# A change to a kernel

A Trainium2 kernel in raw Bass. Each change is traced through the code before it is run; then its result is given, and at the end why.

## The inputs

From the reference program:

~~~python
kernel_name = 'mk_pixart_resid_d4_seqx_r8_2682c3'
~~~

The reference program's inputs, by name, type and shape:

~~~text
x: float32 [2, 512, 128]
ctx_1024: float32 [2, 77, 128]
cond_1024: float32 [2, 128]
mask_BxS_bf0: bool [2, 512]
mask_BxS2_bf0: bool [2, 77]
L0_xcond_W_att: float32 [256, 128]
L0_xcond_V_att: float32 [128, 1]
L0_xcond_Wi: float32 [256, 384]
L0_xcond_Uh: float32 [128, 384]
L0_xcond_b: float32 [384]
L0_ffn_ws1: float32 [128, 128]
L0_ffn_bs1: float32 [128]
L0_ffn_ws2: float32 [128, 128]
L0_ffn_bs2: float32 [128]
L0_ffn_We1: float32 [31, 128, 128]
L0_ffn_Be1: float32 [31, 128]
L0_ffn_We2: float32 [31, 128, 128]
L0_ffn_Be2: float32 [31, 128]
L0_ffn_Wr: float32 [128, 31]
L0_ffn_br: float32 [31]
L1_xcond_n1_w: float32 [6, 256, 128]
L1_xcond_n1_b: float32 [6, 256]
L1_xcond_n2_w: float32 [6, 256, 128]
L1_xcond_n2_b: float32 [6, 256]
L1_xcond_n3_w: float32 [6, 256, 128]
L1_xcond_n3_b: float32 [6, 256]
L1_xcond_qkv_w: float32 [6, 384, 128]
L1_xcond_so_w: float32 [6, 128, 128]
L1_xcond_cq_w: float32 [6, 128, 128]
L1_xcond_ck_w: float32 [6, 128, 128]
L1_xcond_cv_w: float32 [6, 128, 128]
L1_xcond_co_w: float32 [6, 128, 128]
L1_xcond_f1_w: float32 [6, 512, 128]
L1_xcond_f1_b: float32 [6, 512]
L1_xcond_f2_w: float32 [6, 128, 512]
L1_xcond_f2_b: float32 [6, 128]
L1_ffn_w1: float32 [512, 128]
L1_ffn_b1: float32 [512]
L1_ffn_w2: float32 [128, 512]
L1_ffn_b2: float32 [128]
L2_xcond_q_mu: float32 [1, 1, 128]
L2_xcond_q_logsig: float32 [1, 1, 128]
L2_xcond_lnkv_g: float32 [128]
L2_xcond_lnkv_b: float32 [128]
L2_xcond_lnq_g: float32 [128]
L2_xcond_lnq_b: float32 [128]
L2_xcond_lnm_g: float32 [128]
L2_xcond_lnm_b: float32 [128]
L2_xcond_lnp_g: float32 [128]
L2_xcond_lnp_b: float32 [128]
L2_xcond_wk: float32 [128, 128]
L2_xcond_bk: float32 [128]
L2_xcond_wv: float32 [128, 128]
L2_xcond_bv: float32 [128]
L2_xcond_wq: float32 [128, 128]
L2_xcond_bq: float32 [128]
L2_xcond_wu: float32 [128, 128]
L2_xcond_bu: float32 [128]
L2_xcond_w1: float32 [128, 128]
L2_xcond_b1: float32 [128]
L2_xcond_w2: float32 [128, 128]
L2_xcond_b2: float32 [128]
L2_ffn_gate_w: float32 [128, 64]
L2_ffn_shared_gate_w: float32 [128, 1]
L2_ffn_shared_gate_up_w: float32 [128, 512]
L2_ffn_shared_down_w: float32 [256, 128]
L2_ffn_expert_gate_up_w: float32 [64, 128, 128]
L2_ffn_expert_down_w: float32 [64, 64, 128]
L3_xcond_attn1_wq: float32 [128, 1024]
L3_xcond_attn1_wk: float32 [128, 1024]
L3_xcond_attn1_wv: float32 [128, 1024]
L3_xcond_attn1_wo: float32 [1024, 128]
L3_xcond_attn1_bo: float32 [128]
L3_xcond_attn2_wq: float32 [128, 1024]
L3_xcond_attn2_wk: float32 [128, 1024]
L3_xcond_attn2_wv: float32 [128, 1024]
L3_xcond_attn2_wo: float32 [1024, 128]
L3_xcond_attn2_bo: float32 [128]
L3_xcond_ff_w1: float32 [128, 1024]
L3_xcond_ff_b1: float32 [1024]
L3_xcond_ff_w2: float32 [512, 128]
L3_xcond_ff_b2: float32 [128]
L3_xcond_norm1_w: float32 [128, 256]
L3_xcond_norm1_b: float32 [256]
L3_xcond_norm2_w: float32 [128, 256]
L3_xcond_norm2_b: float32 [256]
L3_xcond_norm3_w: float32 [128, 256]
L3_xcond_norm3_b: float32 [256]
L3_ffn_gate_w: float32 [8, 128]
L3_ffn_gate_b: float32 [8]
L3_ffn_w1: float32 [8, 128, 512]
L3_ffn_b1: float32 [8, 512]
L3_ffn_w2: float32 [8, 512, 128]
L3_ffn_b2: float32 [8, 128]
~~~

## The kernel

This version passes the check below. Parts that the changes do not touch are left out, as marked.

~~~python
import math
from collections import namedtuple
from contextlib import ExitStack, contextmanager
import numpy as np
import concourse.bass as bass
from concourse import mybir
F32 = mybir.dt.float32
BF16 = mybir.dt.bfloat16
U8 = mybir.dt.uint8
ALU = mybir.AluOpType
ACT = mybir.ActivationFunctionType
AX = mybir.AxisListType
P = 128
B, T, D = 2, 512, 128
NT = B * T // P
TPB = T // P
S = 77
EPS = 1e-5
GSTEP = 4
# ... lines 20 to 26 stand in the diff
         ("cq", 128), ("cqs", 128), ("ck", 128), ("cks", 128), ("cv", 128), ("co", 512), ("f1", 512), ("f2", 512)]
SLOT = [("q_mu", 1), ("q_ls", 1), ("lnkv_g", 1), ("lnkv_b", 1), ("lnq_g", 1), ("lnq_b", 1), ("lnm_g", 1),
        ("lnm_b", 1), ("bk", 1), ("bv", 1), ("bq", 1), ("b1", 1),
# ... lines 30 to 32 left out
ROWS = [("br0", 31), ("f_b1", 512), ("f_b2", 128), ("bu", 128), ("s_b2", 128), ("lnp_g", 128), ("lnp_b", 128),
        ("xcls", 256), ("bo1", 128), ("bo2", 128), ("ffb2", 128), ("gb3", 8), ("l1f2b", 6 * 128)]
def offsets(layout):
    out, at = {}, 0
# ... lines 37 to 40 left out
def part(tile, layout, name):
    at, n = offsets(layout)[0][name]
    return tile[:, at:at + n]
@contextmanager
def stage(nc, names):
# ... lines 46 to 55 left out
def sbuf(ctx, nc, name, shape, dt=F32):
    return ctx.enter_context(nc.sbuf_tensor(nc.get_next_instruction_name() + name, shape, dt))
def layer_norm(nc, k, src, outT, scale=None, shift=None, keep=None):
# ... lines 59 to 74 left out
        def _(e):
            e.wait_ge(s.var, 1)
            e.tensor_tensor(k.rstd[:], k.var[:], k.mhalf[:], ALU.pow).then_inc(s.rstd, 1)
        @block.tensor
        def _(e):
            for i in range(NT):
                e.wait_ge(s.norm, i + 1)
                e.transpose(k.ps[:, i // TPB, (i % TPB) * P:(i % TPB + 1) * P], xh[:, i, :], k.ident).then_inc(s.turned, 1)
# ... lines 83 to 94 left out
        def _(e):
            for i in range(NT):
                e.transpose(k.ps[:, i // TPB, (i % TPB) * P:(i % TPB + 1) * P], tileT(i), k.ident).then_inc(s.turned, 1)
        @block.vector
        def _(e):
            for b in range(B):
                e.wait_ge(s.turned, TPB * (b + 1))
                e.tensor_tensor(acc[:, TPB * b:TPB * (b + 1), :], acc[:, TPB * b:TPB * (b + 1), :],
                                k.ps[:, b, :].rearrange("p (i d) -> p i d", d=D), ALU.add).then_inc(s.added, 1)
# ... lines 104 to 106 left out
        def _(e):
            for n in range(3):
                for c in range(2):
                    mm = e.matmul(k.ps[:, 0, 4 * n + 2 * c:4 * n + 2 * c + 2], w[n][:, c * P:(c + 1) * P], k.condT,
                                  start=(n == 0 and c == 0), stop=True, skip_group_check=True)
            mm.then_inc(s.made, 1)
# ... lines 113 to 119 left out
def recurrence(nc, k, small, nT, hist):
    g_ = lambda n: part(small, SMALL, n)
    w_h, w_e, v_rep, encT = g_("w_att_h"), g_("w_att_e"), g_("v_rep"), g_("ctxT")
    wi_x, wi_c, uh = g_("wi_x"), g_("wi_c"), g_("uh")
    with ExitStack() as ctx:
# ... lines 125 to 131 left out
        h, total, inv, rh, tr, tz, hh, z, zc, zh, m = (v2[n] for n in "h total inv rh tr tz hh z zc zh m".split())
        rec, pre = v3["rec"], v3["pre"]
        att, sco, rec_r, rec_zh = (k.ps[:, n, :] for n in range(4))
        R, Z, H = 1, 0, 2
# ... lines 136 to 202 left out
                e.tensor_copy(h[:], g_("h0")).then_inc(s.h_ready, 1)
                e.tensor_copy(zh[:], g_("h0")).then_inc(s.zh_ready, 1)
# ... lines 205 to 251 left out
def router(nc, k, nT, wr, E, top, gates, bias=None, normed=False, capacity=None, gate_col=None):
    W = wr.shape[1]
# ... lines 254 to 260 left out
        wide = lambda v: v.unsqueeze(2).to_broadcast([P, NT, E])
# ... lines 262 to 279 left out
            def _(e):
                e.wait_ge(s.step, 4)
                e.activation(lg[:], lg[:], ACT.Exp).then_inc(s.exps, 1)
# ... lines 283 to 399 left out
def gated_experts(nc, k, nT, acc, gates, blocks):
    with ExitStack() as ctx:
# ... lines 402 to 408 left out
        with stage(nc, "load0 load1 gate up act hidden down summed") as (block, s):
# ... lines 410 to 419 left out
            def _(e):
                with e.Fori(0, NPAIR // 2) as turn:
                    for u in range(2):
# ... lines 423 to 427 left out
                        for b in range(B):
                            e.wait_ge(s.hidden, 4 * turn + 2 * u + b + 1)
                            e.wait_ge(s.summed, 32 * turn + 16 * u + 8 * b + 8)
                            for i in range(TPB * b, TPB * (b + 1)):
                                for x in range(2):
                                    mm = e.matmul(tile(down[x], i), hid[u][64 * x:64 * x + 64, i * P:(i + 1) * P],
                                                  w[u][64 * x:64 * x + 64, 2 * P:3 * P], start=(i % TPB == 0), stop=True,
                                                  skip_group_check=True)
# ... lines 436 to 444 left out
            def _(e):
                for i in range(16):
                    e.memset(lead[:, i:i + 1], 0.0).then_inc(s.summed, 1)
                with e.Fori(0, NPAIR // 2) as turn:
                    for u in range(2):
                        for b in range(B):
                            e.wait_ge(s.act, 4 * turn + 2 * u + b + 1)
                            e.wait_ge(s.up, 4 * turn + 2 * u + b + 1)
                            e.tensor_tensor(hid[u][:, b * T:(b + 1) * T], sil[:, b * T:(b + 1) * T], up[:, b, :],
                                            ALU.mult).then_inc(s.hidden, 1)
                        for b in range(B):
                            e.wait_ge(s.down, 4 * turn + 2 * u + b + 1)
                            for x in range(2):
                                for i in range(TPB * b, TPB * (b + 1)):
                                    e.wait_ge(s.summed, 32 * turn + 16 * u + 8 * b + 4 * x + i % TPB + (13 if x else 5))
                                    e.scalar_tensor_tensor(acc[:, i, :], tile(down[x], i),
# ... lines 461 to 481 stand in the diff
                    e.matmul(k.ps[:, 2 * (n % 2) + 1, 0:m], ws, src[:, c:c + m], start=True, stop=True).then_inc(s.made, 1)
                for n, (srcT, rows, _) in enumerate(vparts):
                    if n >= 4:
                        e.wait_ge(s.vkept, n - 3)
# ... lines 486 to 492 stand in the diff
                    rotate(e, flat[j][:, c:c + m], k.ps[:, 2 * (n % 2), 0:m], k.ps[:, 2 * (n % 2) + 1, 0:m],
# ... lines 494 to 618 stand in the diff
        @block.tensor
        def _(e):
            for i in range(NT):
                for c in range(n_c):
                    mm = e.matmul(k.ps[:, i // TPB, (i % TPB) * P:(i % TPB + 1) * P], src[c][:, i * P:(i + 1) * P], w[c],
                                  start=(i % TPB == 0 and c == 0), stop=(c == n_c - 1), skip_group_check=True)
                if i % TPB == TPB - 1:
                    mm.then_inc(s.made, 1)
        @block.vector
        def _(e):
            for b in range(B):
                a = acc[:, TPB * b:TPB * (b + 1), :]
                e.wait_ge(s.made, b + 1)
                e.tensor_tensor(a, a, k.ps[:, b, :].rearrange("p (i d) -> p i d", d=D), ALU.add).then_inc(s.summed, 1)
            if rows is not None:
                for b in range(B):
                    a = acc[:, TPB * b:TPB * (b + 1), :]
                    e.wait_ge(s.summed, b + 1)
                    e.tensor_tensor(a, a, rows.unsqueeze(1).to_broadcast([P, TPB, D]), ALU.add).then_inc(s.summed, 1)
def hidden_layer(nc, k, w, bias, nT, out, func):
    units = [(c, b) for c in range(len(w)) for b in range(B)]
    with stage(nc, "made kept") as (block, s):
        @block.tensor
        def _(e):
            for n, (c, b) in enumerate(units):
                if n >= 8:
                    e.wait_ge(s.kept, n - 7)
                e.matmul(k.ps[:, n % 8, :], w[c], nT[:, b * T:(b + 1) * T], start=True, stop=True).then_inc(s.made, 1)
        @block.scalar
        def _(e):
# ... lines 649 to 666 stand in the diff
            @block.sync
# ... lines 668 to 694 stand in the diff
        vctx = [(ctxT[:, b * S:(b + 1) * S], S, V[0:S, b, :, 0:8]) for b in range(B)]
        keys = [[(b * T + i * P, P, TPB * b + i) for i in range(TPB)] for b in range(B)]
        ckeys = [[(b * S, S, b)] for b in range(B)]
        lo = lambda n, c: (W(n)[:, c * P:(c + 1) * P])
        inv_sqrt = 1.0 / math.sqrt(8.0)
        with nc.Fori(0, 6) as layer:
            with stage(nc, "load") as (block, s):
                @block.sync
                def _(e):
                    e.dma_start(w[:], layers[layer]).then_inc(s.load, 16)
                    e.dma_start(f2b[:], rows[layer].to_broadcast([P, D])).then_inc(s.load, 16)
                    e.wait_ge(s.load, 32)
# ... lines 707 to 722 stand in the diff
                hid = sbuf(c2, nc, "hid", [P, 4, B * T])
                hidden_layer(nc, k, [lo("f1", c) for c in range(4)], [W("f1b")[:, c:c + 1] for c in range(4)], nT,
                             [hid[:, c, :] for c in range(4)], ACT.Gelu)
                project_out(nc, k, [lo("f2", c) for c in range(4)], [hid[:, c, :] for c in range(4)], z, f2b[:])
def add_stream(nc, x, z):
    with stage(nc, "added") as (block, s):
        @block.vector
        def _(e):
            e.tensor_tensor(x[:], x[:], z[:], ALU.add).then_inc(s.added, 1)
ROUND = 12582912.0
F1 = 512
def quantized_net(nc, k, x, w1T, w2T, rows):
    b1, b2 = part(rows, ROWS, "f_b1"), part(rows, ROWS, "f_b2")
    with ExitStack() as ctx:
# ... lines 737 to 752 left out
        sc = sbuf(ctx, nc, "sc", [P, NT])
        back = sbuf(ctx, nc, "back", [P, NT])
        identb = sbuf(ctx, nc, "identb", [P, P], BF16)
        psb = k.psb
        with stage(nc, "load abs total step") as (block, s):
            @block.sync
            def _(e):
                e.dma_start(w1[:], w1T).then_inc(s.load, 16)
                e.dma_start(w2[:], w2T).then_inc(s.load, 16)
            @block.tensor
            def _(e):
                e.wait_ge(s.abs, 2)
                e.matmul(k.ps[:, 0, 0:2], k.ones, wsum[:], start=True, stop=True).then_inc(s.total, 1)
# ... lines 766 to 786 left out
                def _(e):
                    for i in range(NT):
                        if i:
                            e.wait_ge(s.sq, i)
                        e.activation(sq[:, 0:width], src[:, i, :], ACT.Square, accum_out=ms[:, i:i + 1]).then_inc(s.sq, 1)
                @block.gpsimd
                def _(e):
                    e.wait_ge(s.eps, 1)
                    e.tensor_tensor(k.rstd[:], k.var[:], k.mhalf[:], ALU.pow).then_inc(s.rstd, 1)
# ... lines 796 to 820 left out
            def _(e):
                e.tensor_copy(xr[:], k.xh[:]).then_inc(s.copied, 1)
# ... lines 823 to 843 left out
            def _(e):
                for i in range(NT):
                    e.wait_ge(s.made, i + 1)
                    e.scalar_tensor_tensor(hid[:, i, :], k.ps[:, 2 + i % 6, :], back[:, i:i + 1], b1, ALU.mult,
                                           ALU.add).then_inc(s.scaled, 1)
# ... lines 849 to 866 left out
            def _(e):
                for n, (c, b) in enumerate(units):
                    e.wait_ge(s.turned, n + 1)
                    e.activation(hqT[:, c, b * T:(b + 1) * T], psb[:, n % 4, 0:T], ACT.Copy).then_inc(s.kept, 1)
# ... lines 871 to 878 left out
def slots(nc, k, small, x, noise_T, ctx_tok, weights, rows):
    R = lambda n: part(rows, ROWS, n)
    with ExitStack() as ctx:
        w = sbuf(ctx, nc, "w", [P, sum(n for _, n in SLOT)])
        W = lambda n: part(w, SLOT, n)
# ... lines 884 to 896 left out
        at = sbuf(ctx, nc, "at", [P, B, T])
# ... lines 898 to 906 left out
            def _(e):
                e.dma_start(w[:], weights).then_inc(s.load, 16)
                e.wait_ge(s.load, 16)
# ... lines 910 to 930 left out
            def _(e):
                e.wait_ge(s.var, 1)
                e.tensor_tensor(rs[0:S, :], va[0:S, :], k.mhalf[0:S, 0:B], ALU.pow).then_inc(s.rstd, 1)
# ... lines 934 to 960 left out
            def _(e):
                for i in range(NT):
                    mm = e.transpose(k.ps[:, i // TPB, (i % TPB) * P:(i % TPB + 1) * P], hid[:, i * P:(i + 1) * P], k.ident)
                mm.then_inc(s.turned, 1)
            @block.vector
            def _(e):
                e.wait_ge(s.turned, 1)
                for b in range(B):
                    e.tensor_copy(sl[:, TPB * b:TPB * (b + 1), :],
                                  k.ps[:, b, :].rearrange("p (i d) -> p i d", d=D)).then_inc(s.kept, 1)
# ... lines 971 to 1053 left out
                def _(e):
                    e.wait_ge(s.var, 1)
                    e.tensor_tensor(k.rstd[:], k.var[:], k.mhalf[:], ALU.pow).then_inc(s.rstd, 1)
# ... lines 1057 to 1059 left out
    nk = len(keys[0])
# ... lines 1061 to 1064 left out
        V = sbuf(ctx, nc, "V", [P, nk, NH3 * DH3])
        weights = sbuf(ctx, nc, "weights", [P, 3, NH3 * DH3])
        wos = sbuf(ctx, nc, "wos", [P, 8, D])
        nmax = sbuf(ctx, nc, "nmax", [P, 2, TPB, P])
        prob = sbuf(ctx, nc, "prob", [P, 2, nk, T])
        o = sbuf(ctx, nc, "o", [P, TPB, NH3 * DH3])
        inv = sbuf(ctx, nc, "inv", [P, 2, TPB])
        oT = sbuf(ctx, nc, "oT", [P, 8, B * T])
        with stage(nc, "load set") as (block, s):
            @block.sync
            def _(e):
                for n, w in enumerate((wq, wk, wv)):
                    e.dma_start(weights[:, n, :], w).then_inc(s.load, 16)
                e.dma_start(wos[:], wo.rearrange("(c p) n -> p c n", p=P)).then_inc(s.load, 16)
                e.wait_ge(s.load, 64)
            @block.gpsimd
            def _(e):
                e.memset(nmax[:], 0.0).then_inc(s.set, 1)
                e.wait_ge(s.set, 1)
                e.memset(kk[64:65, :, :], 1.0).then_inc(s.set, 1)
# ... lines 1085 to 1163 left out
                def _(e):
                    for c in range(8):
                        for i in range(TPB):
                            mm = e.transpose(k.ps[:, c, i * P:(i + 1) * P], o[:, i, c * P:(c + 1) * P], k.ident)
                        mm.then_inc(s.turned, 1)
                @block.scalar
                def _(e):
                    for c in range(8):
                        e.wait_ge(s.turned, c + 1)
                        e.activation(oT[:, c, b * T:(b + 1) * T], k.ps[:, c, :], ACT.Copy).then_inc(s.kept, 1)
        project_out(nc, k, [wos[:, c, :] for c in range(8)], [oT[:, c, :] for c in range(8)], x, bo)
def glu_net(nc, k, nT, w, x, rows):
    W = lambda n: part(w, CROSS3, n)
    units = [(c, b) for c in range(4) for b in range(B)]
    with ExitStack() as ctx:
        g = sbuf(ctx, nc, "g", [P, 4, B * T])
        hid = sbuf(ctx, nc, "hid", [P, 4, B * T])
        with stage(nc, "made act out") as (block, s):
# ... lines 1182 to 1191 left out
            def _(e):
                for n, (c, b) in enumerate(units):
                    e.wait_ge(s.made, n + 1)
                    e.activation(g[:, c, b * T:(b + 1) * T], k.ps[:, 2 * (n % 4), :], ACT.Gelu,
                                 bias=W("fb1")[:, 4 + c:5 + c]).then_inc(s.act, 1)
            @block.vector
            def _(e):
                for n, (c, b) in enumerate(units):
                    e.wait_ge(s.act, n + 1)
                    e.scalar_tensor_tensor(hid[:, c, b * T:(b + 1) * T], k.ps[:, 2 * (n % 4) + 1, :], W("fb1")[:, c:c + 1],
                                           g[:, c, b * T:(b + 1) * T], ALU.add, ALU.mult).then_inc(s.out, 1)
        project_out(nc, k, [W("fw2")[:, c * P:(c + 1) * P] for c in range(4)], [hid[:, c, :] for c in range(4)], x,
                    part(rows, ROWS, "ffb2"))
def model(nc, A, out, start=0, stop=8):
    with ExitStack() as ctx:
        k = Shared()
        small = sbuf(ctx, nc, "small", [P, sum(n for _, n in SMALL)])
        rows = sbuf(ctx, nc, "rows", [P, sum(n for _, n in ROWS[:-1])])
# ... lines 1210 to 1212 left out
        nT = sbuf(ctx, nc, "nT", [P, B * T])
# ... lines 1214 to 1220 left out
        k.nT = nT
        ps = ctx.enter_context(nc.psum_tensor("ps", [P, 8, 512], F32))
        k.ps = ps[:]
# ... lines 1224 to 1230 stand in the diff
                e.dma_start(x[:], A["x"].rearrange("(i p) d -> p i d", p=P)).then_inc(s.load, 16)
                e.dma_start(small[:], A["small"]).then_inc(s.load, 16)
                e.dma_start(rows[:], A["rows"].to_broadcast([P, rows.shape[1]])).then_inc(s.load, 16)
                e.dma_start(ctx_tok[0:S, :, :], A["ctx"].rearrange("b s d -> s b d")).then_inc(s.load, 16)
                e.wait_ge(s.load, 64)
            @block.gpsimd
            def _(e):
                e.memset(k.mhalf[:], -0.5).then_inc(s.half, 1)
# ... lines 1239 to 1244 left out
        if start <= 1 < stop:
            layer_norm(nc, k, x, nT)
            router(nc, k, nT, g_("wr0"), 31, 3, gates, bias=R("br0"))
            with stage(nc, "one") as (block, s):
                @block.vector
                def _(e):
                    e.memset(gates[:, :, 31:32], 1.0).then_inc(s.one, 1)
            add_stream(nc, x, k.xh)
# ... lines 1253 to 1259 stand in the diff
            quantized_net(nc, k, x, A["qw1"], A["qw2"], rows)
        if start <= 4 < stop:
            layer_norm(nc, k, x, nT)
            slots(nc, k, small, x, nT[:], ctx_tok, A["slot"], rows)
        if start <= 5 < stop:
            layer_norm(nc, k, x, nT)
            router(nc, k, nT, g_("wr2"), 64, 8, gates, normed=True, capacity=64, gate_col=(64, 4))
            gated_experts(nc, k, nT, x, gates, A["blocks2"])
        if start <= 6 < stop:
            layer_norm(nc, k, x, nT, keep=z)
            with ExitStack() as c:
                w = sbuf(c, nc, "w3", [P, sum(n for _, n in CROSS3)])
                W = lambda n: part(w, CROSS3, n)
                mod = sbuf(c, nc, "mod3", [P, 3, 2, B])
                with stage(nc, "load") as (block, s):
                    @block.sync
                    def _(e):
                        e.dma_start(w[:], A["cross3"]).then_inc(s.load, 16)
                        e.wait_ge(s.load, 16)
                modulation(nc, k, [W("nw1"), W("nw2"), W("nw3")], [W("nb1"), W("nb2"), W("nb3")], mod)
                col = lambda n, m: [mod[:, n, m, b:b + 1] for b in range(B)]
# ... lines 1281 to 1296 left out
                    def _(e):
                        e.tensor_copy(gates[:, :, 0:32].rearrange("p i (x c) -> p i x c", c=4),
                                      g8[:].unsqueeze(3).to_broadcast([P, NT, 8, 4])).then_inc(s.spread, 1)
            experts(nc, k, nT, x, gates, A["blocks3"], g_("b2x3")[0:NE, :], ACT.Relu)
        with stage(nc, "stored") as (block, s):
            @block.sync
            def _(e):
                e.dma_start(out.rearrange("(i p) d -> p i d", p=P), x[:]).then_inc(s.stored, 16)
                e.wait_ge(s.stored, 16)
def laid_out(a):
    f = np.float32
    z = lambda *s: np.zeros(s, f)
    def pack(layout, parts):
        out = z(P, sum(n for _, n in layout))
        at = 0
        for name, n in layout:
            v = parts[name]
            assert v.shape[1] == n, (name, v.shape, n)
            out[:v.shape[0], at:at + n] = v
            at += n
        return out
    col = lambda v: np.asarray(v).reshape(-1, P).T
    ctx, cond = a["ctx_1024"], a["cond_1024"]
    half = 4
# ... lines 1321 to 1331 stand in the diff
    b2x3[0:32:4] = a["L3_ffn_b2"]
    small = pack(SMALL, dict(
# ... lines 1334 to 1340 stand in the diff
        return np.stack([np.concatenate([w1, w2, b1[:, None]], 1) for w1, w2, b1 in pairs])
    blocks0 = blocks([(a["L0_ffn_We1"][e], a["L0_ffn_We2"][e], a["L0_ffn_Be1"][e]) for e in range(31)]
                     + [(a["L0_ffn_ws1"], a["L0_ffn_ws2"], a["L0_ffn_bs1"])])
    cut = lambda c: slice(c * P, (c + 1) * P)
# ... lines 1345 to 1359 left out
    layers = []
    for i in range(6):
        g = lambda n: a["L1_xcond_" + n][i]
        q, kk, v = (g("qkv_w")[cut(n)] for n in range(3))
        layers.append(pack(LAYER, dict(
            n1=g("n1_w").T, n2=g("n2_w").T, n3=g("n3_w").T, nb1=col(g("n1_b")), nb2=col(g("n2_b")), nb3=col(g("n3_b")),
            f1b=col(g("f1_b")), q=q.T, qs=q[swap].T, k=kk.T, ks=kk[swap].T, v=v.T, so=spread_rows(g("so_w").T),
            cq=g("cq_w").T, cqs=g("cq_w")[swap].T, ck=g("ck_w").T, cks=g("ck_w")[swap].T, cv=g("cv_w").T,
# ... lines 1368 to 1370 left out
    slot = pack(SLOT, dict(q_mu=col(s_("q_mu")), q_ls=col(s_("q_logsig")),
                           **{n: col(s_(n)) for n in "lnkv_g lnkv_b lnq_g lnq_b lnm_g lnm_b bk bv bq b1".split()},
                           **{n: s_(n) for n in "wk wv wq wu w1 w2".split()}))
    t_ = lambda n: a["L3_xcond_" + n]
    cross3 = pack(CROSS3, dict(nw1=t_("norm1_w"), nw2=t_("norm2_w"), nw3=t_("norm3_w"), nb1=col(t_("norm1_b")),
                               nb2=col(t_("norm2_b")), nb3=col(t_("norm3_b")), fb1=col(t_("ff_b1")), fw1=t_("ff_w1"),
                               fw2=t_("ff_w2").reshape(4, P, D).transpose(1, 0, 2).reshape(P, 512)))
    row = dict(br0=a["L0_ffn_br"], f_b1=a["L1_ffn_b1"], f_b2=a["L1_ffn_b2"], bu=s_("bu"), s_b2=s_("b2"),
               lnp_g=s_("lnp_g"), lnp_b=s_("lnp_b"), xcls=cond, bo1=t_("attn1_bo"), bo2=t_("attn2_bo"), ffb2=t_("ff_b2"),
# ... lines 1380 to 1386 stand in the diff
        a1wq=t_("attn1_wq"), a1wk=t_("attn1_wk"), a1wv=t_("attn1_wv"), a1wo=t_("attn1_wo"),
        a2wq=t_("attn2_wq"), a2wk=t_("attn2_wk"), a2wv=t_("attn2_wv"), a2wo=t_("attn2_wo"), blocks3=blocks3)
def kernel(**inputs):
    import concourse.bacc as _bacc
    from concourse.bass_utils import run_bass_kernel_spmd as _run
    laid = laid_out({n: np.asarray(v) for n, v in inputs.items()})
    nc = _bacc.Bacc("TRN2", target_bir_lowering=False, num_devices=1)
    arrays, A = {}, {}
    for name, v in laid.items():
        v = np.ascontiguousarray(v)
        arrays[f"in_{name}"] = v
        A[name] = nc.dram_tensor(f"in_{name}", v.shape, mybir.dt.from_np(v.dtype), kind="ExternalInput").ap()
# ... lines 1399 to 1402 left out
~~~

## The check

Each version is built for the chip and then run in the instruction-level simulator with its race detector on. The run must end, and the outputs must be finite and agree with the reference within bounds. A version can fail by a data race, a semaphore race, a deadlock, NaN or inf, wrong values, a read of memory that it has not written, or a refusal by the build. The simulator fills memory that was never written with NaN and refuses most reads of bytes that still belong to an earlier tile.

## Change 1, to the kernel above

~~~diff
--- before.py
+++ after.py
@@ -20,7 +20,7 @@
 SMALL = [("ident", 128), ("w_att_h", 128), ("w_att_e", 128), ("v_rep", 128), ("wi_x", 384), ("wi_c", 384),
          ("uh", 384), ("gru_b", 3), ("ctxT", B * S), ("condT", B), ("h0", B),
          ("wr0", 31), ("b2x0", 128),
-         ("bsel", 128), ("qrow", 1), ("krow", 1), ("cos", T), ("sin", T), ("tri", 128), ("ones", 128),
+         ("cos", T), ("sin", T), ("tri", 128), ("ones", 128),
          ("wr2", 65), ("wr3", 8), ("b2x3", 128)]
 LAYER = [("n1", 256), ("n2", 256), ("n3", 256), ("nb1", 2), ("nb2", 2), ("nb3", 2), ("f1b", 4),
          ("q", 128), ("qs", 128), ("k", 128), ("ks", 128), ("v", 128), ("so", 512),
@@ -461,21 +461,29 @@
                                                            gates[:, i, bass.ds(turn * 4 + (2 * u + x), 1)],
                                                            acc[:, i, :], ALU.mult, ALU.add).then_inc(s.summed, 1)
 HG = 4
+NH = 16
+Q_PARTS = (0, 0, 1, 0, 2, 1)
+K_PARTS = (0, 1, 0, 2, 0, 1)
+ROW_MASK = 48
+ROWS_QK = 64
+ROW_MAX = 64
+ROWS_ALL = 66
 def rotate(e, dst, x_ps, xs_ps, cos, sin, tmp, step, base):
     e.tensor_tensor(tmp, xs_ps, sin, ALU.mult).then_inc(step, 1)
     e.tensor_tensor(dst, x_ps, cos, ALU.mult).then_inc(step, 1)
     e.wait_ge(step, base + 2)
     return e.tensor_tensor(dst, dst, tmp, ALU.add)
-def project_rotated(nc, k, jobs, vjob):
+def project_rotated(nc, k, jobs, vjob, parts_dram):
     with ExitStack() as ctx:
         tmp = sbuf(ctx, nc, "tmp", [P, 2, T])
         flat = [sbuf(ctx, nc, f"flat{n}", [P, B * T]) for n in range(len(jobs))]
-        parts = [(n, w, ws, src, c, m) for n, (w, ws, src, cols, _) in enumerate(jobs) for c, m in cols]
+        part3 = [sbuf(ctx, nc, f"part3{n}", [P, 3, B * T], BF16) for n in range(len(jobs))]
+        todo = [(n, w, ws, src, c, m) for n, (w, ws, src, cols, _, _) in enumerate(jobs) for c, m in cols]
         wv, vparts = vjob
-        with stage(nc, "made rots rotated sent vmade vkept") as (block, s):
+        with stage(nc, "made rots rotated rounded rest last stored0 stored1 sent vmade vkept") as (block, s):
             @block.tensor
             def _(e):
-                for n, (_, w, ws, src, c, m) in enumerate(parts):
+                for n, (_, w, ws, src, c, m) in enumerate(todo):
                     if n >= 2:
                         e.wait_ge(s.rotated, n - 1)
                     e.matmul(k.ps[:, 2 * (n % 2), 0:m], w, src[:, c:c + m], start=True, stop=True)
@@ -486,7 +494,7 @@
                     e.matmul(k.ps[0:rows, 4 + n % 4, 0:P], srcT, wv, start=True, stop=True).then_inc(s.vmade, 1)
             @block.vector
             def _(e):
-                for n, (j, _, _, _, c, m) in enumerate(parts):
+                for n, (j, _, _, _, c, m) in enumerate(todo):
                     e.wait_ge(s.made, n + 1)
                     if n >= 2:
                         e.wait_ge(s.rotated, n - 1)
@@ -494,125 +502,197 @@
                            k.cos[:, 0:m], k.sin[:, 0:m], tmp[:, n % 2, 0:m], s.rots, 2 * n).then_inc(s.rotated, 1)
             @block.scalar
             def _(e):
+                for n, (j, _, _, _, c, m) in enumerate(todo):
+                    e.wait_ge(s.rotated, n + 1)
+                    e.activation(part3[j][:, 0, c:c + m], flat[j][:, c:c + m], ACT.Copy).then_inc(s.rounded, 1)
+                    e.wait_ge(s.rest, n + 1)
+                    e.activation(part3[j][:, 1, c:c + m], flat[j][:, c:c + m], ACT.Copy).then_inc(s.rounded, 1)
                 for n, (_, rows, dst) in enumerate(vparts):
                     e.wait_ge(s.vmade, n + 1)
                     e.activation(dst, k.ps[0:rows, 4 + n % 4, 0:P].rearrange("p (h c) -> p h c", c=8),
                                  ACT.Copy).then_inc(s.vkept, 1)
+            @block.gpsimd
+            def _(e):
+                for n, (j, _, _, _, c, m) in enumerate(todo):
+                    e.wait_ge(s.rounded, 2 * n + 1)
+                    e.tensor_tensor(flat[j][:, c:c + m], flat[j][:, c:c + m], part3[j][:, 0, c:c + m],
+                                    ALU.subtract).then_inc(s.rest, 1)
+                    e.wait_ge(s.rounded, 2 * n + 2)
+                    e.wait_ge(s.rest, n + 1)
+                    e.tensor_tensor(part3[j][:, 2, c:c + m], flat[j][:, c:c + m], part3[j][:, 1, c:c + m],
+                                    ALU.subtract).then_inc(s.last, 1)
             @block.sync
             def _(e):
                 ends = 0
-                sent = 0
-                for n, (_, _, _, cols, dst) in enumerate(jobs):
+                for n, (_, _, _, cols, dst, order) in enumerate(jobs):
                     ends += len(cols)
-                    e.wait_ge(s.rotated, ends)
                     m = sum(x for _, x in cols)
+                    e.wait_ge(s.last, ends)
+                    e.wait_ge(s.rounded, 2 * ends)
+                    e.dma_start(parts_dram[n, :, :, 0:m].rearrange("r p t -> p r t"), part3[n][:, :, 0:m]).then_inc((s.stored0, s.stored1)[n], 16)
+                for n, (_, _, _, cols, dst, order) in enumerate(jobs):
+                    m = sum(x for _, x in cols)
+                    e.wait_ge((s.stored0, s.stored1)[n], 16)
+                    for r, which in enumerate(order):
+                        e.dma_start(dst[8 * r:8 * r + 8, :, 0:m],
+                                    parts_dram[n, which, :, 0:m].rearrange("(h d) t -> d h t", d=8)).then_inc(s.sent, 16)
+                e.wait_ge(s.sent, 16 * len(Q_PARTS) * len(jobs))
+def attend(nc, k, qS, kS, keys, V, out, scale, max_dram):
+    units = [(b, g) for b in range(B) for g in range(HG)]
+    NU = len(units)
+    nk = len(keys[0])
+    NK = sum(n for _, n, _ in keys[0])
+    per = 1 if 4 * NK <= 512 else 4
+    steps = [(n, x) for n in range(NU) for x in range(nk)]
+    with ExitStack() as ctx:
+        nmax = sbuf(ctx, nc, "nmax", [P, 2, TPB, 4])
+        nmax2 = sbuf(ctx, nc, "nmax2", [P, 2, TPB, 2, 4], BF16)
+        mrow = sbuf(ctx, nc, "mrow", [8, 2, T], BF16)
+        prob = sbuf(ctx, nc, "prob", [P, 2, 4, T])
+        with stage(nc, "mps mred high split turned mrow stored sent0 sent1 sc prob av kept") as (block, s):
+            @block.tensor
+            def _(e):
+                def max_scores(m, i):
+                    b, g = units[m]
+                    k0 = keys[b][0][0]
+                    for j in range(4):
+                        h = 4 * g + j
+                        at = TPB * per * m + per * i + (j if per == 4 else 0)
+                        if at >= 2 and (per == 4 or j == 0):
+                            e.wait_ge(s.mred, at - 1)
+                        c = 0 if per == 4 else j * NK
+                        mm = e.matmul(k.ps[:, at % 2, c:c + NK], qS[0:ROWS_QK, h, b * T + i * P:b * T + (i + 1) * P],
+                                      kS[0:ROWS_QK, h, k0:k0 + NK], start=(per == 4 or j == 0), stop=True,
+                                      skip_group_check=True)
+                        if per == 4 or j == 3:
+                            mm.then_inc(s.mps, 1)
+                def turn_max(m):
+                    e.wait_ge(s.split, m + 1)
+                    if m:
+                        e.wait_ge(s.mrow, m)
+                    for i in range(TPB):
+                        mm = e.transpose(k.psb[0:8, 7, i * P:(i + 1) * P], nmax2[:, m % 2, i, :, :].rearrange("p r j -> p (r j)"),
+                                         k.identb)
+                    mm.then_inc(s.turned, 1)
+                def weigh(t):
+                    n, x = steps[t]
+                    b, g = units[n]
+                    _, cnt, vi = keys[b][x]
+                    e.wait_ge(s.prob, 2 * t + 2)
+                    if n and x == 0:
+                        e.wait_ge(s.kept, n)
+                    for j in range(4):
+                        mm = e.matmul(k.ps[32 * j:32 * j + 32, 6, :], V[0:cnt, vi, 4 * g + j, :], prob[0:cnt, t % 2, j, :],
+                                      start=(x == 0), stop=(x == nk - 1), skip_group_check=True)
+                    mm.then_inc(s.av, 1)
+                for m in range(2):
+                    for i in range(TPB):
+                        max_scores(m, i)
+                    turn_max(m)
+                for t, (n, x) in enumerate(steps):
+                    b, g = units[n]
+                    if x == 0:
+                        e.wait_ge((s.sent0, s.sent1)[n % 2], 16 * (n // 2 + 1))
+                    k0, cnt, _ = keys[b][x]
+                    for p in range(2):
+                        if t:
+                            e.wait_ge(s.prob, 2 * t - 1 + p)
+                        for j in (2 * p, 2 * p + 1):
+                            mm = e.matmul(k.ps[0:cnt, 2 + j, :], kS[0:ROWS_ALL, 4 * g + j, k0:k0 + cnt],
+                                          qS[0:ROWS_ALL, 4 * g + j, b * T:(b + 1) * T], start=True, stop=True,
+                                          skip_group_check=True)
+                        mm.then_inc(s.sc, 1)
+                    if n + 2 < NU:
+                        for i in range(TPB):
+                            if i % nk == x:
+                                max_scores(n + 2, i)
+                    if t:
+                        weigh(t - 1)
+                    if x == nk - 1 and n + 2 < NU:
+                        turn_max(n + 2)
+                weigh(len(steps) - 1)
+            @block.scalar
+            def _(e):
+                def keep_max(m):
+                    e.wait_ge(s.turned, m + 1)
+                    if m >= 2:
+                        e.wait_ge(s.stored, 16 * (m - 1))
+                    e.activation(mrow[:, m % 2, :], k.psb[0:8, 7, 0:T], ACT.Copy).then_inc(s.mrow, 1)
+                def keep_out(n):
+                    b, g = units[n]
+                    e.wait_ge(s.av, nk * (n + 1))
+                    e.activation(out[:, g, b * T:(b + 1) * T], k.ps[:, 6, :], ACT.Copy).then_inc(s.kept, 1)
+                for m in range(2):
+                    keep_max(m)
+                for t, (n, x) in enumerate(steps):
+                    cnt = keys[units[n][0]][x][1]
+                    for p in range(2):
+                        e.wait_ge(s.sc, 2 * t + p + 1)
+                        if t >= 2:
+                            e.wait_ge(s.av, t - 1)
+                        e.activation(prob[0:cnt, t % 2, 2 * p:2 * p + 2, :], k.ps[0:cnt, 2 + 2 * p:4 + 2 * p, :], ACT.Exp,
+                                     scale=scale).then_inc(s.prob, 1)
+                    if x == 0 and n:
+                        keep_out(n - 1)
+                        if n + 1 < NU:
+                            keep_max(n + 1)
+                keep_out(NU - 1)
+            @block.vector
+            def _(e):
+                for m in range(NU):
+                    if m >= 2:
+                        e.wait_ge(s.turned, m - 1)
+                    for i in range(TPB):
+                        for j in range(per):
+                            at = TPB * per * m + per * i + j
+                            e.wait_ge(s.mps, at + 1)
+                            if per == 4:
+                                ins = e.tensor_reduce(nmax[:, m % 2, i, j:j + 1], k.ps[:, at % 2, 0:NK], AX.X, ALU.max,
+                                                      negate=True)
+                            else:
+                                ins = e.tensor_reduce(nmax[:, m % 2, i, :], k.ps[:, at % 2, 0:4 * NK].rearrange(
+                                    "p (j n) -> p j n", j=4), AX.X, ALU.max, negate=True)
+                            ins.then_inc(s.mred, 1)
+                    e.wait_ge(s.mred, TPB * per * (m + 1))
+                    e.tensor_copy(nmax2[:, m % 2, :, 0, :], nmax[:, m % 2, :, :]).then_inc(s.high, 1)
+                    e.wait_ge(s.high, m + 1)
+                    e.tensor_tensor(nmax2[:, m % 2, :, 1, :], nmax[:, m % 2, :, :], nmax2[:, m % 2, :, 0, :],
+                                    ALU.subtract).then_inc(s.split, 1)
+            @block.sync
+            def _(e):
+                for m, (b, g) in enumerate(units):
+                    e.wait_ge(s.mrow, m + 1)
+                    e.dma_start(max_dram[m], mrow[:, m % 2, :]).then_inc(s.stored, 16)
+                    e.wait_ge(s.stored, 16 * (m + 1))
+                    e.dma_start(qS[ROW_MAX:ROW_MAX + 2, 4 * g:4 * g + 4, b * T:(b + 1) * T],
+                                max_dram[m].rearrange("(r j) t -> r j t", r=2)).then_inc((s.sent0, s.sent1)[m % 2], 16)
+def over_sums(nc, k, out):
+    units = [(b, g) for b in range(B) for g in range(HG)]
+    with ExitStack() as ctx:
+        inv = sbuf(ctx, nc, "inv", [P, B, T])
+        with stage(nc, "sums inv wide scaled") as (block, s):
+            @block.tensor
+            def _(e):
+                for b in range(B):
                     for g in range(HG):
-                        for j in range(4):
-                            e.dma_start(dst[32 * j + 2:32 * j + 10, g, 0:m],
-                                        flat[n][8 * (4 * g + j):8 * (4 * g + j) + 8, 0:m]).then_inc(s.sent, 16)
-                            sent += 16
-                e.wait_ge(s.sent, sent)
-def attend(nc, k, qS, kS, keys, V, out, scale):
-    units = [(b, g) for b in range(B) for g in range(HG)]
-    nk = len(keys[0])
-    NK = max(sum(n for _, n, _ in ks) for ks in keys)
-    with ExitStack() as ctx:
-        nmax = sbuf(ctx, nc, "nmax", [P, TPB, P])
-        q2 = sbuf(ctx, nc, "q2", [P, T])
-        prob = sbuf(ctx, nc, "prob", [P, nk, 4, T])
-        oT = sbuf(ctx, nc, "oT", [P, T])
-        inv = sbuf(ctx, nc, "inv", [P, T])
-        with stage(nc, "zeroed maxed_ps max turned q2 sc prob av oT sums inv out") as (block, s):
-            @block.gpsimd
-            def _(e):
-                e.memset(nmax[:], 0.0).then_inc(s.zeroed, 1)
-            @block.tensor
-            def _(e):
-                def max_scores(n, i):
-                    b, g = units[n]
-                    if n or i:
-                        e.wait_ge(s.max, TPB * n + i)
-                    k0, cnt = keys[b][0][0], sum(x for _, x, _ in keys[b])
-                    for j in range(4):
-                        r = slice(32 * j, 32 * j + 32)
-                        mm = e.matmul(k.ps[:, j, 0:cnt], qS[r, g, b * T + i * P:b * T + (i + 1) * P],
-                                      kS[r, g, k0:k0 + cnt], start=True, stop=True, skip_group_check=True)
-                    mm.then_inc(s.maxed_ps, 1)
-                def turn_max(n):
-                    e.wait_ge(s.max, TPB * (n + 1))
-                    for i in range(TPB):
-                        mm = e.transpose(k.ps[:, 0, i * P:(i + 1) * P], nmax[:, i, :], k.ident)
-                    mm.then_inc(s.turned, 1)
-                for i in range(TPB):
-                    max_scores(0, i)
-                turn_max(0)
+                        mm = e.matmul(k.ps[:, b, :], k.gather[:, g * P:(g + 1) * P], out[:, g, b * T:(b + 1) * T],
+                                      start=(g == 0), stop=(g == HG - 1))
+                    mm.then_inc(s.sums, 1)
                 for n, (b, g) in enumerate(units):
-                    e.wait_ge(s.q2, n + 1)
-                    for x in range(max(nk, TPB)):
-                        if x < nk:
-                            k0, cnt, _ = keys[b][x]
-                            if n or x:
-                                e.wait_ge(s.prob, nk * n + x)
-                            for j in range(4):
-                                r = slice(32 * j, 32 * j + 32)
-                                mm = e.matmul(k.ps[0:cnt, 4 + j, :], kS[r, g, k0:k0 + cnt], q2[r, :],
-                                              start=True, stop=True, skip_group_check=True)
-                            mm.then_inc(s.sc, 1)
-                        if x < TPB and n + 1 < len(units):
-                            max_scores(n + 1, x)
-                    if n + 1 < len(units):
-                        e.wait_ge(s.max, TPB * (n + 2))
-                    e.wait_ge(s.prob, nk * (n + 1))
-                    for x, (_, cnt, vi) in enumerate(keys[b]):
-                        for j in range(4):
-                            h = 4 * g + j
-                            mm = e.matmul(k.ps[32 * j:32 * j + 32, 1, :], V[0:cnt, vi, h, :], prob[0:cnt, x, j, :],
-                                          start=(x == 0), stop=(x == nk - 1), skip_group_check=True)
-                    mm.then_inc(s.av, 1)
-                    if n + 1 < len(units):
-                        turn_max(n + 1)
-                    e.wait_ge(s.oT, n + 1)
-                    e.matmul(k.ps[:, 2, :], k.bsel, oT[:], start=True, stop=True).then_inc(s.sums, 1)
-                    e.wait_ge(s.inv, n + 1)
-            @block.scalar
-            def _(e):
+                    e.wait_ge(s.inv, b + 1)
+                    if n >= 6:
+                        e.wait_ge(s.scaled, n - 5)
+                    e.matmul(k.ps[:, 2 + n % 6, :], k.widen[:, g * P:(g + 1) * P], inv[:, b, :], start=True,
+                             stop=True).then_inc(s.wide, 1)
+            @block.vector
+            def _(e):
+                for b in range(B):
+                    e.wait_ge(s.sums, b + 1)
+                    e.reciprocal(inv[:, b, :], k.ps[:, b, :]).then_inc(s.inv, 1)
                 for n, (b, g) in enumerate(units):
-                    for x, (_, cnt, _) in enumerate(keys[b]):
-                        e.wait_ge(s.sc, nk * n + x + 1)
-                        if n:
-                            e.wait_ge(s.av, n)
-                        e.activation(prob[0:cnt, x, :, :], k.ps[0:cnt, 4:8, :], ACT.Exp, scale=scale).then_inc(s.prob, 1)
-                    e.wait_ge(s.av, n + 1)
-                    if n:
-                        e.wait_ge(s.out, n)
-                    e.activation(oT[:], k.ps[:, 1, :], ACT.Copy).then_inc(s.oT, 1)
-            @block.vector
-            def _(e):
-                e.wait_ge(s.zeroed, 1)
-                def take_max(n):
-                    b, g = units[n]
-                    cnt = sum(x for _, x, _ in keys[b])
-                    for i in range(TPB):
-                        e.wait_ge(s.maxed_ps, TPB * n + i + 1)
-                        if n:
-                            e.wait_ge(s.turned, n)
-                        e.tensor_reduce(nmax[:, i, 0:P:32], k.ps[:, 0:4, 0:cnt], AX.X, ALU.max, negate=True).then_inc(s.max, 1)
-                def add_max(n):
-                    b, g = units[n]
-                    e.wait_ge(s.turned, n + 1)
-                    if n:
-                        e.wait_ge(s.sc, nk * n)
-                    e.tensor_tensor(q2[:], k.ps[:, 0, :], qS[:, g, b * T:(b + 1) * T], ALU.add).then_inc(s.q2, 1)
-                take_max(0)
-                add_max(0)
-                for n, (b, g) in enumerate(units):
-                    if n + 1 < len(units):
-                        take_max(n + 1)
-                        add_max(n + 1)
-                    e.wait_ge(s.sums, n + 1)
-                    e.reciprocal(inv[:], k.ps[:, 2, :]).then_inc(s.inv, 1)
-                    e.wait_ge(s.inv, n + 1)
-                    e.tensor_tensor(out[:, g, b * T:(b + 1) * T], oT[:], inv[:], ALU.mult).then_inc(s.out, 1)
+                    o = out[:, g, b * T:(b + 1) * T]
+                    e.wait_ge(s.wide, n + 1)
+                    e.tensor_tensor(o, o, k.ps[:, 2 + n % 6, :], ALU.mult).then_inc(s.scaled, 1)
 def project_out(nc, k, w, src, acc, rows=None):
     n_c = len(w)
     with stage(nc, "made summed") as (block, s):
@@ -649,18 +729,23 @@
             for n, (c, b) in enumerate(units):
                 e.wait_ge(s.made, n + 1)
                 e.activation(out[c][:, b * T:(b + 1) * T], k.ps[:, n % 8, :], func, bias=bias[c]).then_inc(s.kept, 1)
-def transformer(nc, k, small, x, z, ctxT, layers, masks, rows):
+def transformer(nc, k, small, z, ctxT, layers, masks, rows, sel_dram):
     with ExitStack() as ctx:
         n_cols = sum(n for _, n in LAYER)
         w = sbuf(ctx, nc, "wl", [P, n_cols])
         mod = sbuf(ctx, nc, "mod", [P, 3, 2, B])
-        qS = sbuf(ctx, nc, "qS", [P, HG, B * T])
-        kS = sbuf(ctx, nc, "kS", [P, HG, B * T])
-        cS = sbuf(ctx, nc, "cS", [P, HG, B * S])
+        qS = sbuf(ctx, nc, "qS", [ROWS_ALL, NH, B * T], BF16)
+        kS = sbuf(ctx, nc, "kS", [ROWS_ALL, NH, B * T], BF16)
+        cS = sbuf(ctx, nc, "cS", [ROWS_ALL, NH, B * S], BF16)
         V = sbuf(ctx, nc, "V", [P, NT, 16, 32])
-        mrow = sbuf(ctx, nc, "mrow", [1, B * (T + S)])
+        mrow = sbuf(ctx, nc, "mrow", [1, B * (T + S)], BF16)
         m8 = sbuf(ctx, nc, "m8", [1, B * (T + S)], U8)
         f2b = sbuf(ctx, nc, "f2b", [P, D])
+        sel = sbuf(ctx, nc, "sel", [P, 2 * HG * P])
+        identb = sbuf(ctx, nc, "identb", [P, P], BF16)
+        k.gather, k.widen, k.identb = sel[:, 0:HG * P], sel[:, HG * P:], identb[:]
+        parts_dram = nc.dram_tensor("parts", (2, 3, P, B * T), BF16).ap()
+        max_dram = nc.dram_tensor("maxima", (B * HG, 8, T), BF16).ap()
         nT = k.nT
         W = lambda n: part(w, LAYER, n)
         with stage(nc, "load filled zeroed ones bias sent") as (block, s):
@@ -668,27 +753,31 @@
             def _(e):
                 e.dma_start(m8[:, 0:B * T], masks[0]).then_inc(s.load, 16)
                 e.dma_start(m8[:, B * T:], masks[1]).then_inc(s.load, 16)
+                e.dma_start(sel[:], sel_dram).then_inc(s.load, 16)
                 e.wait_ge(s.bias, 1)
-                e.wait_ge(s.filled, 3)
-                for g in range(HG):
-                    for j in range(4):
-                        e.dma_start(kS[32 * j + 1:32 * j + 2, g, :], mrow[:, 0:B * T]).then_inc(s.sent, 16)
-                        e.dma_start(cS[32 * j + 1:32 * j + 2, g, :], mrow[:, B * T:]).then_inc(s.sent, 16)
-                e.wait_ge(s.sent, 16 * 2 * 4 * HG)
+                e.wait_ge(s.filled, 5)
+                for h in range(NH):
+                    e.dma_start(kS[ROW_MASK:ROW_MASK + 1, h, :], mrow[:, 0:B * T]).then_inc(s.sent, 16)
+                    e.dma_start(cS[ROW_MASK:ROW_MASK + 1, h, :], mrow[:, B * T:]).then_inc(s.sent, 16)
+                e.wait_ge(s.load, 48)
+                e.wait_ge(s.sent, 16 * 2 * NH)
             @block.gpsimd
             def _(e):
                 e.memset(V[:], 0.0).then_inc(s.zeroed, 1)
                 e.wait_ge(s.zeroed, 1)
                 e.memset(V[:, :, :, 8:9], 1.0).then_inc(s.ones, 1)
+            @block.scalar
+            def _(e):
+                e.activation(identb[:], k.ident, ACT.Copy).then_inc(s.ones, 1)
             @block.vector
             def _(e):
-                for dst, col in ((qS, "qrow"), (kS, "krow"), (cS, "krow")):
-                    e.memset(dst[:], 0.0)
-                e.wait_ge(s.load, 32)
+                e.memset(qS[32:ROWS_QK], 1.0).then_inc(s.filled, 1)
+                e.memset(kS[32:ROWS_QK], 0.0).then_inc(s.filled, 1)
+                e.memset(cS[32:ROWS_QK], 0.0).then_inc(s.filled, 1)
+                e.memset(kS[ROW_MAX:ROWS_ALL], 1.0).then_inc(s.filled, 1)
+                e.memset(cS[ROW_MAX:ROWS_ALL], 1.0).then_inc(s.filled, 1)
+                e.wait_ge(s.load, 48)
                 e.tensor_scalar(mrow[:], m8[:], -1e30, None, ALU.mult).then_inc(s.bias, 1)
-                e.wait_ge(s.bias, 1)
-                for dst, col in ((qS, "qrow"), (kS, "krow"), (cS, "krow")):
-                    e.tensor_scalar(dst[:], dst[:], part(small, SMALL, col), None, ALU.add).then_inc(s.filled, 1)
         tok = [(b * T, T) for b in range(B)]
         cols = [(b * S, S) for b in range(B)]
         vtok = [(nT[:, i * P:(i + 1) * P], P, V[:, i, :, 0:8]) for i in range(NT)]
@@ -707,16 +796,20 @@
             modulation(nc, k, [W("n1"), W("n2"), W("n3")], [W("nb1"), W("nb2"), W("nb3")], mod)
             col = lambda n, c: [mod[:, n, c, b:b + 1] for b in range(B)]
             layer_norm(nc, k, z, nT, col(0, 0), col(0, 1))
-            project_rotated(nc, k, [(W("q"), W("qs"), nT, tok, qS), (W("k"), W("ks"), nT, tok, kS)], (W("v"), vtok))
+            project_rotated(nc, k, [(W("k"), W("ks"), nT, tok, kS, K_PARTS), (W("q"), W("qs"), nT, tok, qS, Q_PARTS)],
+                            (W("v"), vtok), parts_dram)
             with ExitStack() as c2:
                 o = sbuf(c2, nc, "o", [P, HG, B * T])
-                attend(nc, k, qS, kS, keys, V, o, inv_sqrt)
+                attend(nc, k, qS, kS, keys, V, o, inv_sqrt, max_dram)
+                over_sums(nc, k, o)
                 project_out(nc, k, [lo("so", c) for c in range(HG)], [o[:, c, :] for c in range(HG)], z)
             layer_norm(nc, k, z, nT, col(1, 0), col(1, 1))
-            project_rotated(nc, k, [(W("cq"), W("cqs"), nT, tok, qS), (W("ck"), W("cks"), ctxT, cols, cS)], (W("cv"), vctx))
+            project_rotated(nc, k, [(W("ck"), W("cks"), ctxT, cols, cS, K_PARTS), (W("cq"), W("cqs"), nT, tok, qS, Q_PARTS)],
+                            (W("cv"), vctx), parts_dram)
             with ExitStack() as c2:
                 o = sbuf(c2, nc, "o", [P, HG, B * T])
-                attend(nc, k, qS, cS, ckeys, V, o, inv_sqrt)
+                attend(nc, k, qS, cS, ckeys, V, o, inv_sqrt, max_dram)
+                over_sums(nc, k, o)
                 project_out(nc, k, [lo("co", c) for c in range(HG)], [o[:, c, :] for c in range(HG)], z)
             layer_norm(nc, k, z, nT, col(2, 0), col(2, 1))
             with ExitStack() as c2:
@@ -1224,7 +1317,7 @@
         k.psb = ps[:].bitcast(BF16)
         g_ = lambda n: part(small, SMALL, n)
         R = lambda n: part(rows, ROWS, n)
-        k.ident, k.tri, k.ones, k.bsel, k.cos, k.sin, k.condT = (g_(n) for n in "ident tri ones bsel cos sin condT".split())
+        k.ident, k.tri, k.ones, k.cos, k.sin, k.condT = (g_(n) for n in "ident tri ones cos sin condT".split())
         with stage(nc, "load half") as (block, s):
             @block.sync
             def _(e):
@@ -1253,7 +1346,7 @@
             experts(nc, k, nT, x, gates, A["blocks0"], g_("b2x0")[0:NE, :], ACT.Gelu)
         if start <= 2 < stop:
             layer_norm(nc, k, x, nT, keep=z)
-            transformer(nc, k, small, x, z, g_("ctxT"), A["layers"], (A["mask1"], A["mask2"]), A["l1f2b"])
+            transformer(nc, k, small, z, g_("ctxT"), A["layers"], (A["mask1"], A["mask2"]), A["l1f2b"], A["sel"])
             add_stream(nc, x, z)
         if start <= 3 < stop:
             layer_norm(nc, k, x, nT)
@@ -1321,11 +1414,11 @@
     inv = 1.0 / 10000.0 ** (np.arange(half, dtype=f) / half)
     ang = np.arange(T, dtype=f)[:, None] * inv.astype(f)
     cos, sin = np.cos(ang).T.astype(f), np.sin(ang).T.astype(f)
-    bsel, qrow, krow = z(P, P), z(P, 1), z(P, 1)
-    for j in range(4):
-        bsel[32 * j + 8, 32 * j:32 * j + 32] = 1
-        qrow[32 * j + 1] = 1
-        krow[32 * j] = 1
+    sel = z(P, 2 * HG * P)
+    for g in range(HG):
+        for j in range(4):
+            sel[32 * j + 8, g * P + 32 * j + g:g * P + 32 * j + 32:HG] = 1
+            sel[32 * j + g, (HG + g) * P + 32 * j:(HG + g) * P + 32 * j + 32] = 1
     wr2 = np.concatenate([a["L2_ffn_gate_w"], a["L2_ffn_shared_gate_w"]], 1)
     b2x0 = np.concatenate([a["L0_ffn_Be2"], a["L0_ffn_bs2"][None]], 0)
     b2x3 = z(32, P)
@@ -1334,7 +1427,7 @@
         ident=np.eye(P, dtype=f), w_att_h=a["L0_xcond_W_att"][:P], w_att_e=a["L0_xcond_W_att"][P:],
         v_rep=np.repeat(a["L0_xcond_V_att"], P, 1), wi_x=a["L0_xcond_Wi"][:P], wi_c=a["L0_xcond_Wi"][P:],
         uh=a["L0_xcond_Uh"], gru_b=col(a["L0_xcond_b"]), ctxT=ctx.transpose(2, 0, 1).reshape(P, B * S), condT=cond.T,
-        h0=cond.T, wr0=a["L0_ffn_Wr"], b2x0=b2x0, bsel=bsel, qrow=qrow, krow=krow,
+        h0=cond.T, wr0=a["L0_ffn_Wr"], b2x0=b2x0,
         cos=np.tile(cos, (32, 1)), sin=np.tile(np.concatenate([-sin, sin], 0), (16, 1)),
         tri=np.triu(np.ones((P, P), f), 1), ones=np.ones((P, P), f), wr2=wr2, wr3=a["L3_ffn_gate_w"].T, b2x3=b2x3))
     def blocks(pairs):
@@ -1380,7 +1473,7 @@
                gb3=a["L3_ffn_gate_b"])
     rows = np.concatenate([np.asarray(row[n]).reshape(1, -1) for n, _ in ROWS[:-1]], 1)
     return dict(
-        x=a["x"].reshape(B * T, D), small=small, rows=rows, ctx=ctx, blocks0=blocks0, layers=np.stack(layers),
+        x=a["x"].reshape(B * T, D), small=small, sel=sel, rows=rows, ctx=ctx, blocks0=blocks0, layers=np.stack(layers),
         mask1=a["mask_BxS_bf0"].reshape(1, B * T), mask2=a["mask_BxS2_bf0"].reshape(1, B * S),
         l1f2b=a["L1_xcond_f2_b"].reshape(6, 1, D), qw1=a["L1_ffn_w1"].T,
         qw2=a["L1_ffn_w2"].T.reshape(4, P, D).transpose(1, 0, 2), slot=slot, blocks2=blocks2, cross3=cross3,
~~~

### Trace

1. Hunks in order.
- `SMALL` loses `bsel`, `qrow` and `krow`.
- Constants are added: 16 heads, six part pairs, mask row 48, and max rows 64 and 65.
- `project_rotated` splits each projection into three bf16 parts, stores them in `parts_dram`, and reloads them as 48 rows.
- `attend` is rewritten: banks 0 and 1 hold maxima, 2 to 5 scores, 6 weighted values, 7 the turned maxima. Maxima pass through `max_dram`.
- `over_sums` is new and uses banks 0 to 7.
- `transformer` gets new bf16 tiles, `sel`, `identb`, and setup counts of 48 and 5.
- Call sites put k before q.
- `model` and `laid_out` pass `sel`.

2. Setup. Is every row of qS, kS and cS written before it is read? Part rows are `dst[8 * r:8 * r + 8]` for r = 0..5, which is rows 0..47. Memsets cover `[32:ROWS_QK]`, rows 32..63. `kS` and `cS` rows 64..65 get 1.0, and `qS` rows 64..65 come from `attend`. Memset starts 32 and 64 sit on quadrants. Row 48 has q = 1 and k = mask; rows 49..63 have q = 1 and k = 0. `filled` receives five increments and sync waits for 5 before the mask DMAs, so the memset of row 48 precedes them. Three loads give 48, and both vector and sync wait for it. The 32 mask DMAs total 16*2*16 = 512, which is waited in full. `mrow` and its destinations are both bf16, so no HWDGE cast arises, as the Trainium skill's DMA page requires. `s.ones` has two incrementers but no wait.

3. `project_rotated`, n = 0. Vector raises `rotated` to 1. ACT writes part 0, `rounded` 1. GpSimd waits 1, writes flat minus part 0 in place, `rest` 1. ACT waits for that and writes part 1, `rounded` 2. GpSimd waits for 2 and for its own `rest` 1, writes part 2, `last` 1. For n = 3 the counts are 7, 4, 8, 4. Does GpSimd overwrite flat while ACT reads it? The first overwrite waits for `rounded` 2n+1, and the second only reads flat. All GpSimd operands are in SBUF. Vector never waits on ACT here, so PE finishes the rotations; PE's `vkept` waits are met after ACT's loop. No cycle appears.

4. The DRAM round trip. Job 0 has two columns, so `ends` = 2: `last` 2 and `rounded` 4. Job 1 gives 4 and 8. Each store has its own semaphore, `stored0` or `stored1`, waited to 16 before the reloads. Twelve reloads give 192 = 16*6*2, which is waited. The reload view `(h d) t -> d h t` is 8 x 16 x m against `dst[8r:8r+8, :, 0:m]`, with only dim 0 stepping partitions. For cS, m = 154 = B*S fits. The part pairs are (0,0),(0,1),(1,0),(0,2),(2,0),(1,1), the six leading products.

5. `attend`, self case: nk = 4, NK = 512, per = 4. at = 16m + 4i + j. For at = 2, bank 0, PE waits `mred` 1, meaning reduce 0 is done; at = 127 waits 126. Vector reads bank at%2 after `mps` at+1. Cross case: 4*77 = 308, per = 1, at = 4m + i; four heads share one bank with `start` only at j = 0. The other column ranges find cleared bits and overwrite, as the PSUM page states.

6. Maximum chain. Vector for m = 2 waits `turned` 1, so both readers of slot 0 of `nmax2` are past. The copy waits `mred` for all reduces, and the subtraction waits `high` m+1. `turn_max(m)` waits `split` m+1 and `mrow` m, so ACT has left bank 7 before it is rewritten. The bf16 transpose writes 128 elements from aligned offsets, an even run in bf16, safe under the pairwise rule. `identb` is bf16 also. The result is rows (r j), which the DMA places as partitions 64+r, heads 4g+j.

7. Could `sent0` reach 16 from a mixture of m = 0 and m = 2? Keep_max(2) runs on ACT at n = 1, x = 0, after exponentials whose scores PE issued only after `sent0` >= 16. So m = 2 is issued after m = 0 landed in full. The same argument holds for `sent1` one unit later. Unit 7 waits `sent1` 64 and unit 6 `sent0` 64, so nothing remains in flight. `stored` is serialised by `wait_ge(s.stored, 16 * (m + 1))`.

8. Does the pipeline deadlock? Cross case, t = 0: scores wait `sent0` 16, which needs keep_max(0), done before ACT's loop. PE then does maxima 2 and `turn_max(2)`, waiting `mrow` 2, met by keep_max(1). At t = 1: scores wait `prob` 1 and 2; maxima 3 need vector m = 3, which waits `turned` 2; weigh(0) raises `av` to 1; ACT then runs keep_out(0) and keep_max(2), which needs `turned` 3, already issued. `turn_max(3)` waits `mrow` 3, and weigh(0) stands before it, so it is met. At t = 2, `sent0` 32 follows from keep_max(2), and weigh(1) waits `kept` 1. At t = 7 neither maxima nor turns are issued; weigh(7) and keep_out(7) close it. With nk = 4, `turn_max` comes at x = 3, later than ACT's keep at x = 0.

9. Score and probability slots. PE rewrites banks 2,3 after `prob` 2t-1 and banks 4,5 after 2t, which are the halves of step t-1. ACT rewrites `prob[t%2]` after `av` t-1, that is weigh(t-2). Bank 6 gets four quadrants with `start=(x == 0)`, each its own zero region, guarded by `kept` n. No bank has two engines on it.

10. `over_sums`. Gather puts head (g,j)'s sum in rows 32j+g, +4, and so on. Over g all 32 rows are filled, so the reciprocal sees no zero. Widen reads row 32j+g and spreads it to 32 rows. Banks are 2+n%6; n = 6 waits `scaled` 1 and n = 7 waits 2. The scaling of `o` begins after every gather matmul, because PE issues `wide` after both sums.

11. Values: the negated maximum has a high and a low bf16 part. Its residual error is common to every key of a query and cancels in the division. A wholly masked row subtracts the same bf16 value it added, so it stays finite.

12. Space: the transformer tiles are about 110 KiB and `attend` adds about 34 KiB. The printed model tiles give about 45 KiB, near 189 KiB of roughly 208. Some tiles are in omitted lines, but the margin is not within 5 KiB.

13. Names: `sel` is built, returned, and passed as `A["sel"]`. No printed line uses `bsel`, `qrow` or `krow` afterwards. Whether omitted lines do cannot be seen.

14. Weighing: no fault was found. The riskiest access is the DMA of maxima into `qS[64:66]` beside running score matmuls. It is closed by `e.wait_ge((s.sent0, s.sent1)[n % 2], 16 * (n // 2 + 1))` and by maxima reading only rows 0..63. Remaining doubt lies in builder checks. The forecast is a pass.

Verdict before the run: it passes the check (chance of passing: 83 in 100).

### Result

The version passed the check.

## Why change 1 passed

A near version failed with a semaphore race:

~~~text
SemaphoreRace: SP (I-2294) waits for semaphore $189 I-2176stored >= 16, which can be met by SP (I-2289) (incremented it to 16) and also by SP (I-2292) (incremented it to 32): on hardware the wait may pass after either.
~~~

From that version to this one:

~~~diff
--- before.py
+++ after.py
@@ -481,5 +481,5 @@
         todo = [(n, w, ws, src, c, m) for n, (w, ws, src, cols, _, _) in enumerate(jobs) for c, m in cols]
         wv, vparts = vjob
-        with stage(nc, "made rots rotated rounded rest last stored sent vmade vkept") as (block, s):
+        with stage(nc, "made rots rotated rounded rest last stored0 stored1 sent vmade vkept") as (block, s):
             @block.tensor
             def _(e):
@@ -530,8 +530,8 @@
                     e.wait_ge(s.last, ends)
                     e.wait_ge(s.rounded, 2 * ends)
-                    e.dma_start(parts_dram[n, :, :, 0:m].rearrange("r p t -> p r t"), part3[n][:, :, 0:m]).then_inc(s.stored, 16)
+                    e.dma_start(parts_dram[n, :, :, 0:m].rearrange("r p t -> p r t"), part3[n][:, :, 0:m]).then_inc((s.stored0, s.stored1)[n], 16)
                 for n, (_, _, _, cols, dst, order) in enumerate(jobs):
                     m = sum(x for _, x in cols)
-                    e.wait_ge(s.stored, 16 * (n + 1))
+                    e.wait_ge((s.stored0, s.stored1)[n], 16)
                     for r, which in enumerate(order):
                         e.dma_start(dst[8 * r:8 * r + 8, :, 0:m],
@@ -550,5 +550,5 @@
         mrow = sbuf(ctx, nc, "mrow", [8, 2, T], BF16)
         prob = sbuf(ctx, nc, "prob", [P, 2, 4, T])
-        with stage(nc, "mps mred high split turned mrow stored sent sc prob av kept") as (block, s):
+        with stage(nc, "mps mred high split turned mrow stored sent0 sent1 sc prob av kept") as (block, s):
             @block.tensor
             def _(e):
@@ -593,5 +593,5 @@
                     b, g = units[n]
                     if x == 0:
-                        e.wait_ge(s.sent, 16 * (n + 1))
+                        e.wait_ge((s.sent0, s.sent1)[n % 2], 16 * (n // 2 + 1))
                     k0, cnt, _ = keys[b][x]
                     for p in range(2):
@@ -666,5 +666,5 @@
                     e.wait_ge(s.stored, 16 * (m + 1))
                     e.dma_start(qS[ROW_MAX:ROW_MAX + 2, 4 * g:4 * g + 4, b * T:(b + 1) * T],
-                                max_dram[m].rearrange("(r j) t -> r j t", r=2)).then_inc(s.sent, 16)
+                                max_dram[m].rearrange("(r j) t -> r j t", r=2)).then_inc((s.sent0, s.sent1)[m % 2], 16)
 def over_sums(nc, k, out):
     units = [(b, g) for b in range(B) for g in range(HG)]
~~~

The change puts two parts stores in flight before either is waited on. In `project_rotated` sync issues both `dma_start(parts_dram[n, ...])` before its first wait for a store, because the reloads stand in a second loop. The reloads of job 0 need store 0 in full. `e.wait_ge((s.stored0, s.stored1)[n], 16)` guarantees that, since each semaphore gets exactly one increment of 16 in the stage.

The near version used one `s.stored` for both stores and waited `16 * (n + 1)`. Its message fits those lines: SP waits for `stored` >= 16, which I-2289 (to 16) and I-2292 (to 32) can both meet. These are likely the stores of jobs 0 and 1. `attend` also has a `stored`, but sync waits `16 * (m + 1)` right after each store there.

The deciding rule comes from the message and from the Trainium skill's DMA page: with two DMAs in flight on one semaphore, parts of the later one's increments can fill the count before the earlier has landed, so a wait for the earlier alone needs a semaphore that the later does not increment. On a chip the near version could reload stale parts of job 0; that is not run.

The trace in hindsight. The forecast was right. Step 4 decided it: "Each store has its own semaphore"; step 7 applied the same test to `sent0` and `sent1`.

Step 12 is false: "The printed model tiles give about 45 KiB". The printed allocations are `small` 3465 columns, `rows` 1831 and `nT` 1024, or 25,280 bytes, about 24.7 KiB. The rest stands in left-out lines, so 45 KiB was a guess.

Step 9 is false as worded: "No bank has two engines on it". PE writes bank 6 and ACT reads it, ordered by `av` and `kept`.

The pass settles the doubts on space, builder checks and leftover uses of `bsel`, `qrow` and `krow`, which step 13 left to unseen lines.

To carry over. When a change issues several DMAs before the first wait on them, check that each wait for one of them has a semaphore which no other DMA increments, unless the wait counts that increment or the increment is ordered after the wait or after the increments that the wait counted.
